# A change to a kernel

A Trainium2 kernel in raw Bass. Each change is traced through the code before it is run; then its result is given, and at the end why.

## The inputs

From the reference program:

~~~python
kernel_name = 'mk_dlrm_tower_d1_rec_r8_702ea5'
~~~

The reference program's inputs, by name, type and shape:

~~~text
r_dense_x: float32 [2048, 128]
ids: int32 [2048, 26]
tbl_0: float32 [1250, 128]
tbl_1: float32 [12500, 128]
tbl_2: float32 [1250, 128]
tbl_3: float32 [125000, 128]
tbl_4: float32 [1250, 128]
tbl_5: float32 [1250, 128]
tbl_6: float32 [1000, 128]
tbl_7: float32 [1000, 128]
tbl_8: float32 [12500, 128]
tbl_9: float32 [1000, 128]
tbl_10: float32 [1000, 128]
tbl_11: float32 [1000, 128]
tbl_12: float32 [1000, 128]
tbl_13: float32 [1250, 128]
tbl_14: float32 [12500, 128]
tbl_15: float32 [1000, 128]
tbl_16: float32 [1000, 128]
tbl_17: float32 [12500, 128]
tbl_18: float32 [12500, 128]
tbl_19: float32 [1000, 128]
tbl_20: float32 [12500, 128]
tbl_21: float32 [1250, 128]
tbl_22: float32 [1000, 128]
tbl_23: float32 [1250, 128]
tbl_24: float32 [1250, 128]
tbl_25: float32 [12500, 128]
W_top1: float32 [479, 512]
b_top1: float32 [512]
W_top2: float32 [512, 256]
b_top2: float32 [256]
W_top3: float32 [256, 1]
~~~

## The kernel

This version passes the check below.

~~~python
from contextlib import ExitStack
import concourse.bass as bass
from concourse import mybir
F32 = mybir.dt.float32
F32R = mybir.dt.float32r
I32 = mybir.dt.int32
I16 = mybir.dt.int16
ALU = mybir.AluOpType
ACT = mybir.ActivationFunctionType
B, D, F = 2048, 128, 26
NF = F + 1
H1, H2 = 512, 256
P = 128
TILE = P
STEP = 2 * TILE
TILES, STEPS = B // TILE, B // STEP
N1, N2 = H1 // P, H2 // P
OH_FIELDS = (6, 7, 9, 10, 11, 12, 15, 16, 19, 22)
OH_ROWS = 1000
NOH = len(OH_FIELDS)
KT = -(-OH_ROWS // P)
KB = 1
UNIT = 2
UNITS = NOH // UNIT
FILLS = KT // KB
BUFS = 12
RUNS, RUN, PITCH = 3, 171, 172
FILL = RUNS * RUN
assert UNIT * STEP <= FILL and RUN < PITCH
GATHERED = tuple(f for f in range(F) if f not in OH_FIELDS)
NG = len(GATHERED)
NV = NG + 1
SLOT_OF = (F,) + GATHERED + OH_FIELDS
QF = 4
NQ = NG // QF
assert NOH % UNIT == 0 and KT % KB == 0 and NG % QF == 0
FIRST_UNITS = 3
FIRST_NQ = NQ + 1
RING = 8
assert UNIT * (UNITS - FIRST_UNITS) == QF
S4, SM, HALF_P = 4, 2, 64
GROUPS = TILE // S4
BANKG = 8
GBANKS = GROUPS // BANKG
GCOLS = SM * NF
DQ, DB = 4, 3
LAST_D = DQ * DB + 1
LAST_N = NF // DB
KZ = DQ * NF + LAST_N
ROW_J = NF + LAST_D
Z_DMAS = DQ + DB
WRAP = NF - LAST_D
TURN_DMAS = 2 * S4
assert NF * (NF - 1) // 2 == NF * LAST_D and LAST_N * DB == NF and KZ <= P
def units_of(t):
    return UNITS if t else FIRST_UNITS
def quads_of(tile):
    return NQ if tile > 1 else FIRST_NQ
def quad_at(tile, k):
    return NQ * tile + min(tile, 2) + k
def quad_slot(k):
    return 1 + QF * k if k < NQ else NV + UNIT * FIRST_UNITS
def chunk_rows(k):
    return min(P, OH_ROWS - P * k)
def tower_kernel(nc, x, ids_g, ids_oh, gathered, oh_tables, w1_pairs, w1_dense, w2, w3, b1, b2, out):
    ctx = ExitStack()
    with ctx:
        sb = lambda name, shape, dt=F32: ctx.enter_context(nc.sbuf_tensor(name, shape, dt))
        ps = lambda name, shape: ctx.enter_context(nc.psum_tensor(name, shape, F32))
        sem = lambda name: ctx.enter_context(nc.semaphore(name))
        ident = sb("ident", [P, P])
        row_i = sb("row_i", [P, KT], I32)
        row_of = sb("row_of", [P, KT])
        tab = sb("tab", [P, NOH, 2, KT, D], F32R)
        NSTAGE = 11
        with nc.sbuf_tensor("stage", [P, NSTAGE, 512], F32) as stage:
            pass
        w1_sb = sb("w1_sb", [P, DB + 1, H1])
        w2_sb = sb("w2_sb", [P, N1, H2])
        z = [sb(f"z{e}", [P, 2, S4, DB, GROUPS]) for e in range(2)]
        h1 = sb("h1", [P, N1, STEP])
        w3_sb = sb("w3_sb", [P, N2])
        b1_sb = sb("b1_sb", [P, N1])
        b2_sb = sb("b2_sb", [P, N2])
        idx = sb("idx", [P, quad_at(TILES, 0), QF], I32)
        xs = [sb(f"xs{e}", [P, STEP]) for e in range(2)]
        rows = [sb(f"rows{r}", [P, QF, D]) for r in range(RING)]
        ids_b = sb("ids_b", [P, UNITS, RUNS, PITCH], I16)
        onehot = [sb(f"onehot{r}", [P, FILL + 1], F32R) for r in range(BUFS)]
        emb = [sb(f"emb{e}", [P, STEP, NF]) for e in range(2)]
        gram = sb("gram", [P, SM, NF, GROUPS])
        h2 = sb("h2", [P, N2, STEP])
        y_sb = sb("y_sb", [HALF_P + 1, TILE])
        turn = [nc.dram_tensor(f"turn{u}", (S4 * NF, ROW_J * GROUPS), F32) for u in range(2)]
        ps_t = [ps(f"ps_t{i}", [P, QF, TILE]) for i in range(2)]
        ps_g = [ps(f"ps_g{i}", [P, 512]) for i in range(2)]
        ps_o = [ps(f"ps_o{i}", [P, UNIT, STEP]) for i in range(2)]
        ps_l = [ps(f"ps_l{i}", [P, 2, STEP]) for i in range(2)]
        consts_made = sem("consts_made")
        row_made = sem("row_made")
        small_in = sem("small_in")
        idx_in = [sem(f"idx_in{i}") for i in range(2)]
        ids_in = [sem(f"ids_in{o}") for o in range(UNITS)]
        x_in = [sem(f"x_in{u}") for u in range(2)]
        x_kept = sem("x_kept")
        rows_in = [sem(f"rows_in{r}") for r in range(RING)]
        chunk_in = [sem(f"chunk_in{r}") for r in range(NSTAGE)]
        chunk_h = sem("chunk_h")
        chunk_l = sem("chunk_l")
        gram_zeroed = sem("gram_zeroed")
        onehot_made = sem("onehot_made")
        onehot_used = sem("onehot_used")
        unit_kept = sem("unit_kept")
        quad_turned = sem("quad_turned")
        quad_kept = sem("quad_kept")
        gram_done = sem("gram_done")
        gram_kept = [sem(f"gram_kept{h}") for h in range(2)]
        turn_out = [sem(f"turn_out{u}") for u in range(2)]
        z_in = [sem(f"z_in{u}") for u in range(2)]
        weights_in = sem("weights_in")
        w1_done = sem("w1_done")
        w1_tail = sem("w1_tail")
        h1_made = sem("h1_made")
        w2_done = sem("w2_done")
        h2_made = sem("h2_made")
        w3_done = sem("w3_done")
        y_made = sem("y_made")
        y_out = sem("y_out")
        block = ctx.enter_context(nc.Block())
        f32 = lambda ap: ap.bitcast(F32)
        chunks = []
        for n in range(NOH):
            for ks in (range(0, KT // 2), range(KT // 2, KT)):
                chunks.append((n, ks))
        NCHUNKS = len(chunks)
        LOADS = [sum(1 for k in ks if chunk_rows(k) < P) + 1 for n, ks in chunks]
        def stage_of(c):
            return stage[:, c % NSTAGE, :]
        def chunk_count(c):
            return 16 * sum(LOADS[b] for b in range(c + 1) if b % NSTAGE == c % NSTAGE)
        def chunk_parts(c):
            n, ks = chunks[c]
            at = stage_of(c)
            full = [k for k in ks if chunk_rows(k) == P]
            at = at.rearrange("p (k d) -> p k d", d=D)
            a, b = full[0], full[-1] + 1
            pieces = [(oh_tables[n][P * a:P * b, :].rearrange("(k p) d -> p k d", p=P), at[:, 0:b - a, :],
                       tab[:, n, 0, a:b, :], tab[:, n, 1, a:b, :])]
            for k in ks:
                r = chunk_rows(k)
                if r < P:
                    pieces.append((oh_tables[n][P * k:P * k + r, :], at[0:r, k - a, :],
                                   tab[0:r, n, 0, k, :], tab[0:r, n, 1, k, :]))
            return pieces
        def unit_at(t, o):
            return t * UNITS + o - (UNITS - FIRST_UNITS if t else 0)
        def fill_at(t, o, h):
            return unit_at(t, o) * FILLS + h
        def ids_loaded(t, o):
            return 16 * (t + (o < FIRST_UNITS))
        def by_vector(e, a, b, c0, c1):
            return emb[e][:, c0:c1, a:b]
        def x_of(t):
            return emb[t % 2][:].rearrange("p (u g s) f -> p u s g f", u=2, s=S4)[:, :, :, :, 0]
        def strip_at(s):
            return HALF_P * (s // SM) + NF * (s % SM), s % SM
        def strip_out(u, s):
            p, c = strip_at(s)
            to = turn[u].ap().rearrange("(s i) n -> s i n", s=S4)
            own = gram[p:p + NF, c].rearrange("p j g -> p (j g)")
            wrap = gram[p + WRAP:p + NF, c].rearrange("p j g -> p (j g)")
            return [(own, to[s, :, 0:NF * GROUPS]), (wrap[:, 0:LAST_D * GROUPS], to[s, WRAP:, NF * GROUPS:])]
        def z_back(tile):
            row = ROW_J * GROUPS
            u, e = tile % 2, tile // 2 % 2
            to = z[e][:, u].rearrange("p s d g -> p s (d g)")
            return [(bass.AP(turn[u], (DB * q + 1) * GROUPS, [[row + GROUPS, NF], [NF * row, S4], [1, DB * GROUPS]]),
                     to[NF * q:NF * (q + 1), :, :]) for q in range(DQ)] + [
                    (bass.AP(turn[u], LAST_D * GROUPS + LAST_N * blk * (row + GROUPS),
                             [[row + GROUPS, LAST_N], [NF * row, S4], [1, GROUPS]]),
                     z[e][DQ * NF:KZ, u, :, blk, :]) for blk in range(DB)]
        def tail_chunk(u, n):
            if u == 0:
                return ps_o[0][:].rearrange("p a b -> p (a b)")[:, TILE * n:TILE * (n + 1)]
            return (ps_o[1], ps_t[0])[n // 2][:, n % 2, 0:TILE]
        def gram_of(h):
            return gram[0:P].rearrange("p s j g -> p (s j) g")[:, :, BANKG * h:BANKG * (h + 1)]
        def products_of(h):
            return ps_g[h % 2][0:P, 0:BANKG * GCOLS].rearrange("p (g c) -> p c g", c=GCOLS)
        @block.gpsimd
        def _(pool):
            nc.gpsimd.memset(ident[:], 0.0).then_inc(consts_made, 1)
            nc.gpsimd.iota(row_i[:], pattern=[[P, KT]], base=0, channel_multiplier=1).then_inc(consts_made, 1)
            pool.wait_ge(consts_made, 2)
            nc.gpsimd.affine_select(out=ident[:], in_=ident[:], compare_op=ALU.not_equal, fill=1.0, base=0,
                                    pattern=[[-1, P]], channel_multiplier=1).then_inc(consts_made, 1)
            def gather(tile, k):
                m = quad_at(tile, k)
                if m >= RING:
                    pool.wait_ge(quad_turned, m - RING + 1)
                for i in range(QF):
                    f = SLOT_OF[quad_slot(k) + i]
                    nc.gpsimd.indirect_dma_start(
                        out=rows[m % RING][:, i, :], out_offset=None,
                        in_=gathered[GATHERED.index(f)] if f in GATHERED else oh_tables[OH_FIELDS.index(f)],
                        in_offset=bass.IndirectOffsetOnAxis(ap=idx[:, m, i:i + 1], axis=0),
                    ).then_inc(rows_in[m % RING], 16)
            for tile in range(TILES):
                if tile < 2:
                    pool.wait_ge(idx_in[tile], 16)
                for k in range(quads_of(tile)):
                    gather(tile, k)
        @block.sync
        def _(sp):
            def load_x(t):
                if t >= 2:
                    sp.wait_ge(w1_done, 2 * (t - 1))
                sp.dma_start(xs[t % 2][:], x[t]).then_inc(x_in[t % 2], 16)
            def load_ids(t, o):
                if t and o < units_of(t - 1):
                    sp.wait_ge(onehot_made, fill_at(t - 1, o, FILLS - 1) + 1)
                sp.dma_start(ids_b[:, o], ids_oh[t, o].partition_broadcast(P)).then_inc(ids_in[o], 16)
            def load_chunk(c):
                if c >= NSTAGE:
                    sp.wait_ge(chunk_l, c - NSTAGE + 1)
                for src, at, _, _ in chunk_parts(c):
                    sp.dma_start(at, src).then_inc(chunk_in[c % NSTAGE], 16)
            def load_weights():
                sp.dma_start(w1_sb[0:KZ, 0:DB, :], w1_pairs).then_inc(weights_in, 16)
                sp.dma_start(w1_sb[:, DB, :], w1_dense).then_inc(weights_in, 16)
                sp.dma_start(w2_sb[:], w2).then_inc(weights_in, 16)
            def spread(tile):
                u = tile % 2
                for h in range(2):
                    sp.wait_ge(gram_kept[h], GBANKS // 2 * (tile + 1))
                if tile >= 2:
                    sp.wait_ge(z_in[u], Z_DMAS * 16 * (tile // 2))
                for s in range(S4 // 2 if tile == TILES - 1 else S4):
                    for src, to in strip_out(u, s):
                        sp.dma_start(to, src).then_inc(turn_out[u], 16)
            def fetch_z(tile):
                u = tile % 2
                t = tile // 2
                if t >= 2:
                    sp.wait_ge(w1_done, 2 * (t - 1))
                sp.wait_ge(turn_out[u], TURN_DMAS * 16 * (tile // 2 + 1))
                for src, to in z_back(tile)[:DQ] if tile == TILES - 1 else z_back(tile):
                    sp.dma_start(to, src).then_inc(z_in[u], 16)
            def store_y(t):
                sp.wait_ge(y_made, t + 1)
                for u in range(2):
                    sp.dma_start(out.rearrange("b o -> o b")[:, STEP * t + TILE * u:STEP * t + TILE * (u + 1)],
                                 y_sb[HALF_P * u:HALF_P * u + 1, :]).then_inc(y_out, 16)
            def store_tail(u):
                sp.wait_ge(y_made, STEPS + u)
                a = STEP * (STEPS - 1) + TILE * u
                sp.dma_start(out.rearrange("b o -> o b")[:, a:a + TILE], y_sb[HALF_P * u:HALF_P * u + 1, :]).then_inc(y_out, 16)
            sp.dma_start(idx[:, 0:FIRST_NQ, :], ids_g[:, 0:FIRST_NQ, :]).then_inc(idx_in[0], 16)
            for c in range(4):
                load_chunk(c)
            sp.dma_start(idx[:, FIRST_NQ:, :], ids_g[:, FIRST_NQ:, :]).then_inc(idx_in[1], 16)
            load_x(0)
            for c in range(4, NCHUNKS):
                load_chunk(c)
                if c == NCHUNKS - 4:
                    for o in range(UNITS):
                        load_ids(1, o)
            load_x(1)
            spread(0)
            sp.wait_ge(chunk_l, NCHUNKS)
            fetch_z(0)
            load_weights()
            for o in range(UNITS):
                load_ids(2, o)
            for t in range(1, STEPS):
                spread(2 * t - 1)
                fetch_z(2 * t - 1)
                if t + 2 < STEPS:
                    load_ids(t + 2, 0)
                    load_ids(t + 2, 1)
                    load_ids(t + 2, 2)
                spread(2 * t)
                fetch_z(2 * t)
                if t + 1 < STEPS:
                    load_x(t + 1)
                if t + 2 < STEPS:
                    load_ids(t + 2, 3)
                    load_ids(t + 2, 4)
                if t + 1 < STEPS:
                    store_y(t - 1)
            spread(TILES - 1)
            fetch_z(TILES - 1)
            store_y(STEPS - 2)
            store_tail(0)
            store_tail(1)
            sp.wait_ge(y_out, 32 * STEPS)
        @block.scalar
        def _(act):
            def chunk(c):
                act.wait_ge(chunk_in[c % NSTAGE], chunk_count(c))
                for _, at, hi, _ in chunk_parts(c):
                    last = nc.scalar.copy(hi, at)
                last.then_inc(chunk_h, 1)
            def keep_unit(t, o):
                n = unit_at(t, o)
                act.wait_ge(onehot_used, fill_at(t, o, FILLS - 1) + 1)
                a = NV + UNIT * o
                nc.scalar.copy(by_vector(t % 2, a, a + UNIT, 0, STEP), ps_o[n % 2][:].rearrange("p f b -> p b f")).then_inc(unit_kept, 1)
            def keep_quad(tile, k):
                m = quad_at(tile, k)
                a, b = quad_slot(k), quad_slot(k) + QF
                cols = TILE * (tile % 2)
                act.wait_ge(quad_turned, m + 1)
                nc.scalar.copy(by_vector(tile // 2 % 2, a, b, cols, cols + TILE), ps_t[m % 2][:, 0:b - a, :].rearrange("p f b -> p b f")
                               ).then_inc(quad_kept, 1)
            def keep_gram(tile):
                if tile:
                    act.wait_ge(turn_out[(tile - 1) % 2], TURN_DMAS * 16 * ((tile + 1) // 2))
                for h in range(1, GBANKS, 2):
                    act.wait_ge(gram_done, GBANKS * tile + h + 1)
                    nc.scalar.copy(gram_of(h), products_of(h)).then_inc(gram_kept[h % 2], 1)
            def layer1(t, bank):
                act.wait_ge(w1_done, 2 * t + bank + 1)
                for i in range(2):
                    n = 2 * bank + i
                    nc.scalar.activation(h1[:, n, :], ps_l[bank][:, i, :], ACT.Relu, bias=b1_sb[:, n:n + 1]
                                         ).then_inc(h1_made, 1)
            def layer2(t):
                act.wait_ge(w2_done, t + 1)
                if t:
                    act.wait_ge(w3_done, t)
                for n in range(N2):
                    last = nc.scalar.activation(h2[:, n, :], ps_l[0][:, n, :], ACT.Relu, bias=b2_sb[:, n:n + 1])
                last.then_inc(h2_made, 1)
            def tail_layer1(u):
                for half in range(2):
                    act.wait_ge(w1_tail, 2 * u + (half if u else 1) + 1)
                    for n in range(2 * half, 2 * half + 2):
                        nc.scalar.activation(h1[:, n, TILE * u:TILE * (u + 1)], tail_chunk(u, n), ACT.Relu,
                                             bias=b1_sb[:, n:n + 1]).then_inc(h1_made, 1)
            def tail_layer2(u):
                act.wait_ge(w2_done, STEPS + u)
                act.wait_ge(w3_done, STEPS - 1 + u)
                for n in range(N2):
                    last = nc.scalar.activation(h2[:, n, TILE * u:TILE * (u + 1)], ps_l[0][:, n, TILE * u:TILE * (u + 1)],
                                                ACT.Relu, bias=b2_sb[:, n:n + 1])
                last.then_inc(h2_made, 1)
            def keep_x(t):
                act.wait_ge(x_in[t % 2], 16 * (t // 2 + 1))
                nc.scalar.copy(x_of(t), xs[t % 2][:].rearrange("p (u s g) -> p u s g", s=S4, g=GROUPS)).then_inc(x_kept, 1)
            for o in range(FIRST_UNITS):
                act.dma_start(ids_b[:, o], ids_oh[0, o].partition_broadcast(P)).then_inc(ids_in[o], 16)
            for dst, src in ((b1_sb, b1), (b2_sb, b2), (w3_sb, w3)):
                act.dma_start(dst[:], src).then_inc(small_in, 16)
            def chunks_to(a, b):
                for c in range(a, b):
                    chunk(c)
            chunks_to(0, 6)
            keep_x(0)
            chunks_to(6, 8)
            keep_unit(0, 0)
            keep_quad(0, 0)
            chunks_to(8, 12)
            keep_unit(0, 1)
            keep_quad(0, 1)
            chunks_to(12, 16)
            keep_unit(0, 2)
            keep_quad(0, 2)
            keep_quad(0, 3)
            chunks_to(16, NCHUNKS)
            keep_quad(0, 4)
            keep_gram(0)
            keep_unit(1, 0)
            keep_quad(1, 0)
            keep_unit(1, 1)
            keep_quad(1, 1)
            keep_unit(1, 2)
            keep_quad(1, 2)
            keep_unit(1, 3)
            keep_quad(1, 3)
            keep_unit(1, 4)
            keep_quad(1, 4)
            keep_gram(1)
            act.wait_ge(small_in, 48)
            for t in range(1, STEPS - 1):
                a, b = 2 * t, 2 * t + 1
                keep_x(t)
                keep_quad(a, 0)
                keep_unit(t + 1, 0)
                keep_quad(a, 1)
                keep_unit(t + 1, 1)
                keep_quad(a, 2)
                keep_unit(t + 1, 2)
                keep_quad(a, 3)
                layer1(t - 1, 0)
                keep_gram(a)
                keep_quad(b, 0)
                layer1(t - 1, 1)
                keep_quad(b, 1)
                keep_unit(t + 1, 3)
                keep_quad(b, 2)
                layer2(t - 1)
                keep_unit(t + 1, 4)
                keep_quad(b, 3)
                keep_gram(b)
            t, a, b = STEPS - 1, TILES - 2, TILES - 1
            keep_x(t)
            for k in range(NQ):
                keep_quad(a, k)
            keep_gram(a)
            layer1(t - 1, 0)
            layer1(t - 1, 1)
            keep_quad(b, 0)
            keep_quad(b, 1)
            layer2(t - 1)
            keep_quad(b, 2)
            keep_quad(b, 3)
            keep_gram(b)
            for h in range(2):
                act.wait_ge(gram_kept[h], GBANKS // 2 * TILES)
            act.wait_ge(z_in[1], Z_DMAS * 16 * (STEPS - 1))
            for s in range(S4 // 2, S4):
                for src, to in strip_out(1, s):
                    act.dma_start(to, src).then_inc(turn_out[1], 16)
            tail_layer1(0)
            act.wait_ge(turn_out[1], TURN_DMAS * 16 * STEPS)
            for src, to in z_back(TILES - 1)[DQ:]:
                act.dma_start(to, src).then_inc(z_in[1], 16)
            tail_layer2(0)
            tail_layer1(1)
            tail_layer2(1)
        @block.vector
        def _(dve):
            def chunk(c):
                dve.wait_ge(chunk_h, c + 1)
                for _, at, hi, lo in chunk_parts(c):
                    last = nc.vector.tensor_tensor(lo, at, f32(hi), ALU.subtract)
                last.then_inc(chunk_l, 1)
            def make(t, o, h):
                n = fill_at(t, o, h)
                if h == 0:
                    dve.wait_ge(ids_in[o], ids_loaded(t, o))
                if n >= BUFS:
                    dve.wait_ge(onehot_used, n - BUFS + 1)
                r = chunk_rows(h)
                nc.vector.tensor_scalar(onehot[n % BUFS][0:r, 0:FILL].rearrange("p (a b) -> p a b", a=RUNS),
                                        ids_b[0:r, o, :, 0:RUN], row_of[0:r, h:h + 1], None, ALU.is_equal
                                        ).then_inc(onehot_made, 1)
            def makes(t, first, end):
                if t < STEPS:
                    for n in range(first, end):
                        make(t, n // FILLS, n % FILLS)
            def keep_gram(tile):
                if tile:
                    dve.wait_ge(turn_out[(tile - 1) % 2], TURN_DMAS * 16 * ((tile + 1) // 2))
                for h in range(0, GBANKS, 2):
                    dve.wait_ge(gram_done, GBANKS * tile + h + 1)
                    nc.vector.tensor_copy(gram_of(h), products_of(h)).then_inc(gram_kept[h % 2], 1)
            def keep_y(t):
                dve.wait_ge(w3_done, t + 1)
                if t:
                    dve.wait_ge(y_out, 32 * t)
                for u in range(2):
                    last = by_item(u)
                last.then_inc(y_made, 1)
            def by_item(u):
                p = HALF_P * u
                return nc.vector.tensor_copy(y_sb[p:p + 1, :].rearrange("p (g s) -> p s g", s=S4),
                                             ps_l[1][p:p + 1, 0, 0:TILE].rearrange("p (s g) -> p s g", s=S4))
            def keep_tail(u):
                dve.wait_ge(w3_done, STEPS + u)
                if u == 0:
                    dve.wait_ge(y_out, 32 * (STEPS - 1))
                by_item(u).then_inc(y_made, 1)
            dve.wait_ge(consts_made, 2)
            nc.vector.tensor_copy(row_of[:], row_i[:]).then_inc(row_made, 1)
            for i in range(2):
                nc.vector.memset(ps_g[i][:], 0.0).then_inc(gram_zeroed, 1)
            dve.wait_ge(row_made, 1)
            per = NCHUNKS // UNITS
            ALL = UNITS * FILLS
            makes(0, 0, FILLS)
            for c in range(per):
                chunk(c)
            for c in range(per, per * FIRST_UNITS):
                n = FILLS // per * c
                makes(0, n, n + FILLS // per)
                chunk(c)
            makes(1, 0, FILLS)
            keep_gram(0)
            for c in range(per * FIRST_UNITS, per * (FIRST_UNITS + 1)):
                chunk(c)
            makes(1, FILLS, 2 * FILLS)
            for c in range(per * (FIRST_UNITS + 1), NCHUNKS):
                chunk(c)
            makes(1, 2 * FILLS, ALL)
            keep_gram(1)
            makes(2, 0, BUFS)
            for t in range(1, STEPS - 1):
                a, b = 2 * t, 2 * t + 1
                makes(t + 1, BUFS, 4 * FILLS)
                keep_gram(a)
                makes(t + 1, 4 * FILLS, ALL)
                makes(t + 2, 0, FILLS)
                keep_y(t - 1)
                keep_gram(b)
                makes(t + 2, FILLS, BUFS)
            t, a, b = STEPS - 1, TILES - 2, TILES - 1
            keep_gram(a)
            keep_gram(b)
            keep_y(t - 1)
            keep_tail(0)
            keep_tail(1)
        @block.tensor
        def _(pe):
            def unit(t, o):
                n = unit_at(t, o)
                if n >= 2:
                    pe.wait_ge(unit_kept, n - 1)
                if t < 2:
                    pe.wait_ge(chunk_l, 2 * UNIT * (o + 1))
                for h in range(FILLS):
                    m = fill_at(t, o, h)
                    pe.wait_ge(onehot_made, m + 1)
                    for i in range(KB):
                        k = KB * h + i
                        r = chunk_rows(k)
                        for j in range(UNIT):
                            for part in range(2):
                                last = nc.tensor.matmul(
                                    ps_o[n % 2][:, j, :], tab[0:r, UNIT * o + j, part, k, :],
                                    onehot[m % BUFS][0:r, STEP * j:STEP * (j + 1)], start=(k, j, part) == (0, 0, 0),
                                    stop=(k, j, part) == (KT - 1, UNIT - 1, 1), skip_group_check=True)
                    last.then_inc(onehot_used, 1)
            def quad(tile, k):
                m = quad_at(tile, k)
                if m >= 2:
                    pe.wait_ge(quad_kept, m - 1)
                pe.wait_ge(rows_in[m % RING], 16 * QF * (m // RING + 1))
                for i in range(QF):
                    last = nc.tensor.transpose(ps_t[m % 2][:, i, :], rows[m % RING][:, i, :], ident[:])
                last.then_inc(quad_turned, 1)
            def products(tile):
                t, cols = tile // 2, TILE * (tile % 2)
                pe.wait_ge(quad_kept, quad_at(tile + 1, 0))
                pe.wait_ge(unit_kept, unit_at(t + 1, 0))
                pe.wait_ge(x_kept, t + 1)
                for h in range(GBANKS):
                    if tile or h >= 2:
                        pe.wait_ge(gram_kept[h % 2], (GBANKS * tile + h) // 2)
                    for g in range(BANKG):
                        b = cols + S4 * (BANKG * h + g)
                        for q in range(S4 // SM):
                            v = emb[t % 2][:, b + SM * q:b + SM * (q + 1), :].rearrange("p b f -> p (b f)")
                            last = nc.tensor.matmul(ps_g[h % 2][HALF_P * q:HALF_P * q + GCOLS, GCOLS * g:GCOLS * (g + 1)],
                                                    v, v, start=True, stop=True)
                    last.then_inc(gram_done, 1)
            def w1_part(n, blk):
                return w1_sb[0:P if blk == DB else KZ, blk, P * n:P * (n + 1)]
            def z_part(t, blk, a, b):
                return z[t % 2][0:KZ, a:b, :, blk, :].rearrange("p u s g -> p (u s) g")
            def layer1(t, bank):
                if bank == 0:
                    for u in range(2):
                        pe.wait_ge(z_in[u], Z_DMAS * 16 * (t + 1))
                    if t:
                        pe.wait_ge(h2_made, t)
                    else:
                        pe.wait_ge(weights_in, 48)
                elif t:
                    pe.wait_ge(y_made, t)
                for i in range(2):
                    for blk in range(DB):
                        nc.tensor.matmul(ps_l[bank][:, i, :], w1_part(2 * bank + i, blk), z_part(t, blk, 0, 2),
                                         start=blk == 0, stop=False)
                    last = nc.tensor.matmul(ps_l[bank][:, i, :], w1_part(2 * bank + i, DB), xs[t % 2][:],
                                            start=False, stop=True)
                last.then_inc(w1_done, 1)
            def tail_x(u):
                for n in range(N1):
                    nc.tensor.matmul(tail_chunk(u, n), w1_part(n, DB), xs[(STEPS - 1) % 2][:, TILE * u:TILE * (u + 1)],
                                     start=n == 0 or (u, n) == (1, 2), stop=False, skip_group_check=True)
            def tail_z(u):
                pe.wait_ge(z_in[u], Z_DMAS * 16 * STEPS)
                for n in range(N1):
                    for blk in range(DB):
                        last = nc.tensor.matmul(tail_chunk(u, n), w1_part(n, blk), z_part(STEPS - 1, blk, u, u + 1),
                                                start=False, stop=blk == DB - 1, skip_group_check=True)
                    if n % 2:
                        last.then_inc(w1_tail, 1)
            def layer2(t):
                for c in range(N1):
                    pe.wait_ge(h1_made, N1 * t + max(c + 1, 2))
                    for n in range(N2):
                        last = nc.tensor.matmul(ps_l[0][:, n, :], w2_sb[:, c, P * n:P * (n + 1)], h1[:, c, :],
                                                start=(c, n) == (0, 0), stop=(c, n) == (N1 - 1, N2 - 1),
                                                skip_group_check=True)
                last.then_inc(w2_done, 1)
            def tail_layer2(u):
                pe.wait_ge(h2_made, STEPS - 1 + u)
                cols = slice(TILE * u, TILE * (u + 1))
                for c in range(N1):
                    pe.wait_ge(h1_made, N1 * (STEPS - 1 + u) + c + 1)
                    for n in range(N2):
                        last = nc.tensor.matmul(ps_l[0][:, n, cols], w2_sb[:, c, P * n:P * (n + 1)], h1[:, c, cols],
                                                start=(c, n) == (0, 0), stop=(c, n) == (N1 - 1, N2 - 1),
                                                skip_group_check=True)
                last.then_inc(w2_done, 1)
            def outputs(us):
                for n in range(N2):
                    for u in us:
                        last = nc.tensor.matmul(ps_l[1][HALF_P * u:HALF_P * u + 1, 0, 0:TILE], w3_sb[:, n:n + 1],
                                                h2[:, n, TILE * u:TILE * (u + 1)], start=n == 0, stop=n == N2 - 1,
                                                skip_group_check=True)
                last.then_inc(w3_done, 1)
            def layer3(t):
                pe.wait_ge(h2_made, t + 1)
                outputs(range(2))
            def tail_layer3(u):
                pe.wait_ge(h2_made, STEPS + u)
                pe.wait_ge(y_made, STEPS - 1 + u)
                outputs([u])
            pe.wait_ge(consts_made, 3)
            pe.wait_ge(gram_zeroed, 2)
            unit(0, 0)
            quad(0, 0)
            unit(0, 1)
            quad(0, 1)
            unit(0, 2)
            quad(0, 2)
            quad(0, 3)
            quad(0, 4)
            products(0)
            unit(1, 0)
            quad(1, 0)
            unit(1, 1)
            quad(1, 1)
            unit(1, 2)
            quad(1, 2)
            unit(1, 3)
            quad(1, 3)
            unit(1, 4)
            quad(1, 4)
            products(1)
            pe.wait_ge(small_in, 48)
            for t in range(1, STEPS - 1):
                a, b = 2 * t, 2 * t + 1
                quad(a, 0)
                unit(t + 1, 0)
                quad(a, 1)
                unit(t + 1, 1)
                quad(a, 2)
                unit(t + 1, 2)
                quad(a, 3)
                layer1(t - 1, 0)
                products(a)
                quad(b, 0)
                layer1(t - 1, 1)
                quad(b, 1)
                unit(t + 1, 3)
                quad(b, 2)
                layer2(t - 1)
                unit(t + 1, 4)
                quad(b, 3)
                layer3(t - 1)
                products(b)
            t, a, b = STEPS - 1, TILES - 2, TILES - 1
            for k in range(NQ):
                quad(a, k)
            products(a)
            layer1(t - 1, 0)
            layer1(t - 1, 1)
            quad(b, 0)
            quad(b, 1)
            layer2(t - 1)
            quad(b, 2)
            quad(b, 3)
            products(b)
            layer3(t - 1)
            tail_x(0)
            tail_z(0)
            tail_x(1)
            tail_layer2(0)
            tail_z(1)
            tail_layer3(0)
            tail_layer2(1)
            tail_layer3(1)
def kernel(**inputs):
    import numpy as np
    import concourse.bacc as bacc
    from concourse.bass_utils import run_bass_kernel_spmd
    arrays = {name: np.ascontiguousarray(a) for name, a in inputs.items()}
    ids = arrays.pop("ids")
    assert ids.dtype == np.int32 and max(OH_ROWS, 1) < 1 << 15
    low = ids.view(np.int16).reshape(B, F, 2)[:, list(OH_FIELDS), 0]
    low = low.reshape(STEPS, STEP, NOH).transpose(0, 2, 1).reshape(STEPS, UNITS, UNIT * STEP)
    low = np.pad(low, ((0, 0), (0, 0), (0, FILL - UNIT * STEP))).reshape(STEPS, UNITS, RUNS, RUN)
    arrays["ids_oh"] = np.ascontiguousarray(np.pad(low, ((0, 0), (0, 0), (0, 0), (0, PITCH - RUN))))
    quads = [(tile, k) for tile in range(TILES) for k in range(quads_of(tile))]
    arrays["ids_g"] = np.ascontiguousarray(np.stack(
        [ids[TILE * tile:TILE * (tile + 1), list(SLOT_OF[quad_slot(k):quad_slot(k) + QF])] for tile, k in quads], axis=1))
    x = arrays.pop("r_dense_x").reshape(STEPS, 2, GROUPS, S4, D)
    arrays["x"] = np.ascontiguousarray(x.transpose(0, 4, 1, 3, 2).reshape(STEPS, D, STEP))
    w1 = arrays.pop("W_top1")
    pairs = NF * (NF - 1) // 2
    row = np.zeros((NF, NF), np.int64)
    a, b = np.triu_indices(NF, k=1)
    row[a, b] = row[b, a] = np.arange(pairs)
    vec = np.array(SLOT_OF)
    laid = np.zeros((KZ, DB, H1), w1.dtype)
    for blk in range(DB):
        for q in range(DQ):
            i = np.arange(NF)
            laid[q * NF + i, blk] = w1[row[vec[i], vec[(i + DB * q + blk + 1) % NF]]]
        i = LAST_N * blk + np.arange(LAST_N)
        laid[DQ * NF:, blk] = w1[row[vec[i], vec[(i + LAST_D) % NF]]]
    arrays["w1_pairs"] = laid
    arrays["w1_dense"] = np.ascontiguousarray(w1[pairs:])
    arrays["w2"] = np.ascontiguousarray(arrays.pop("W_top2").reshape(N1, P, H2).transpose(1, 0, 2))
    arrays["w3"] = np.ascontiguousarray(arrays.pop("W_top3").reshape(N2, P).T)
    arrays["b1"] = np.ascontiguousarray(arrays.pop("b_top1").reshape(N1, P).T)
    arrays["b2"] = np.ascontiguousarray(arrays.pop("b_top2").reshape(N2, P).T)
    nc = bacc.Bacc("TRN2", target_bir_lowering=False, num_devices=1, dynamic_dma_scratch_size=8192)
    ap = {name: nc.dram_tensor(name, a.shape, mybir.dt.from_np(a.dtype), kind="ExternalInput").ap()
          for name, a in arrays.items()}
    out = nc.dram_tensor("y", (B, 1), F32, kind="ExternalOutput").ap()
    tower_kernel(nc, ap["x"], ap["ids_g"], ap["ids_oh"], [ap[f"tbl_{f}"] for f in GATHERED],
                 [ap[f"tbl_{f}"] for f in OH_FIELDS], ap["w1_pairs"], ap["w1_dense"],
                 ap["w2"], ap["w3"], ap["b1"], ap["b2"], out)
    return run_bass_kernel_spmd(nc, [arrays], core_ids=[0]).results[0]["y"]
~~~

## The check

Each version is built for the chip and then run in the instruction-level simulator with its race detector on. The run must end, and the outputs must be finite and agree with the reference within bounds. A version can fail by a data race, a semaphore race, a deadlock, NaN or inf, wrong values, a read of memory that it has not written, or a refusal by the build. The simulator fills memory that was never written with NaN and refuses most reads of bytes that still belong to an earlier tile.

## Change 1, to the kernel above

~~~diff
--- before.py
+++ after.py
@@ -71,6 +71,7 @@
         ident = sb("ident", [P, P])
         row_i = sb("row_i", [P, KT], I32)
         row_of = sb("row_of", [P, KT])
+        last_row = sb("last_row", [P, 1])
         tab = sb("tab", [P, NOH, 2, KT, D], F32R)
         NSTAGE = 11
         with nc.sbuf_tensor("stage", [P, NSTAGE, 512], F32) as stage:
@@ -109,6 +110,7 @@
         chunk_l = sem("chunk_l")
         gram_zeroed = sem("gram_zeroed")
         onehot_made = sem("onehot_made")
+        onehot_act = sem("onehot_act")
         onehot_used = sem("onehot_used")
         unit_kept = sem("unit_kept")
         quad_turned = sem("quad_turned")
@@ -156,6 +158,8 @@
             return t * UNITS + o - (UNITS - FIRST_UNITS if t else 0)
         def fill_at(t, o, h):
             return unit_at(t, o) * FILLS + h
+        def made_by(t, o, h):
+            return unit_at(t, o) * (FILLS - 1) + h + 1
         def ids_loaded(t, o):
             return 16 * (t + (o < FIRST_UNITS))
         def by_vector(e, a, b, c0, c1):
@@ -218,7 +222,8 @@
                 sp.dma_start(xs[t % 2][:], x[t]).then_inc(x_in[t % 2], 16)
             def load_ids(t, o):
                 if t and o < units_of(t - 1):
-                    sp.wait_ge(onehot_made, fill_at(t - 1, o, FILLS - 1) + 1)
+                    sp.wait_ge(onehot_made, made_by(t - 1, o, FILLS - 2))
+                    sp.wait_ge(onehot_act, unit_at(t - 1, o) + 1)
                 sp.dma_start(ids_b[:, o], ids_oh[t, o].partition_broadcast(P)).then_inc(ids_in[o], 16)
             def load_chunk(c):
                 if c >= NSTAGE:
@@ -352,33 +357,54 @@
                 act.dma_start(ids_b[:, o], ids_oh[0, o].partition_broadcast(P)).then_inc(ids_in[o], 16)
             for dst, src in ((b1_sb, b1), (b2_sb, b2), (w3_sb, w3)):
                 act.dma_start(dst[:], src).then_inc(small_in, 16)
+            def make(t, o):
+                if t >= STEPS:
+                    return
+                n, r = fill_at(t, o, FILLS - 1), chunk_rows(KT - 1)
+                act.wait_ge(ids_in[o], ids_loaded(t, o))
+                if n >= BUFS:
+                    act.wait_ge(onehot_used, n - BUFS + 1)
+                to = onehot[n % BUFS][0:r, 0:FILL]
+                nc.scalar.activation(to.rearrange("p (a b) -> p a b", a=RUNS), ids_b[0:r, o, :, 0:RUN], ACT.Abs, bias=last_row[0:r])
+                nc.scalar.activation(to, f32(to), ACT.Relu, bias=1.0, scale=-1.0).then_inc(onehot_act, 1)
             def chunks_to(a, b):
                 for c in range(a, b):
                     chunk(c)
+            act.wait_ge(row_made, 2)
+            make(0, 0)
             chunks_to(0, 6)
             keep_x(0)
+            make(0, 1)
             chunks_to(6, 8)
             keep_unit(0, 0)
+            make(0, 2)
             keep_quad(0, 0)
             chunks_to(8, 12)
             keep_unit(0, 1)
+            make(1, 0)
             keep_quad(0, 1)
             chunks_to(12, 16)
             keep_unit(0, 2)
+            make(1, 1)
             keep_quad(0, 2)
             keep_quad(0, 3)
             chunks_to(16, NCHUNKS)
             keep_quad(0, 4)
             keep_gram(0)
             keep_unit(1, 0)
+            make(1, 2)
             keep_quad(1, 0)
             keep_unit(1, 1)
+            make(1, 3)
             keep_quad(1, 1)
             keep_unit(1, 2)
+            make(1, 4)
             keep_quad(1, 2)
             keep_unit(1, 3)
+            make(2, 0)
             keep_quad(1, 3)
             keep_unit(1, 4)
+            make(2, 1)
             keep_quad(1, 4)
             keep_gram(1)
             act.wait_ge(small_in, 48)
@@ -387,10 +413,13 @@
                 keep_x(t)
                 keep_quad(a, 0)
                 keep_unit(t + 1, 0)
+                make(t + 1, 2)
                 keep_quad(a, 1)
                 keep_unit(t + 1, 1)
+                make(t + 1, 3)
                 keep_quad(a, 2)
                 keep_unit(t + 1, 2)
+                make(t + 1, 4)
                 keep_quad(a, 3)
                 layer1(t - 1, 0)
                 keep_gram(a)
@@ -398,9 +427,11 @@
                 layer1(t - 1, 1)
                 keep_quad(b, 1)
                 keep_unit(t + 1, 3)
+                make(t + 2, 0)
                 keep_quad(b, 2)
                 layer2(t - 1)
                 keep_unit(t + 1, 4)
+                make(t + 2, 1)
                 keep_quad(b, 3)
                 keep_gram(b)
             t, a, b = STEPS - 1, TILES - 2, TILES - 1
@@ -438,6 +469,8 @@
                 last.then_inc(chunk_l, 1)
             def make(t, o, h):
                 n = fill_at(t, o, h)
+                if h == FILLS - 1:
+                    return
                 if h == 0:
                     dve.wait_ge(ids_in[o], ids_loaded(t, o))
                 if n >= BUFS:
@@ -477,6 +510,7 @@
             for i in range(2):
                 nc.vector.memset(ps_g[i][:], 0.0).then_inc(gram_zeroed, 1)
             dve.wait_ge(row_made, 1)
+            nc.vector.tensor_scalar(last_row[:], row_of[:, KT - 1:KT], -1.0, None, ALU.mult).then_inc(row_made, 1)
             per = NCHUNKS // UNITS
             ALL = UNITS * FILLS
             makes(0, 0, FILLS)
@@ -521,7 +555,10 @@
                     pe.wait_ge(chunk_l, 2 * UNIT * (o + 1))
                 for h in range(FILLS):
                     m = fill_at(t, o, h)
-                    pe.wait_ge(onehot_made, m + 1)
+                    if h < FILLS - 1:
+                        pe.wait_ge(onehot_made, made_by(t, o, h))
+                    else:
+                        pe.wait_ge(onehot_act, unit_at(t, o) + 1)
                     for i in range(KB):
                         k = KB * h + i
                         r = chunk_rows(k)
~~~

### Trace

1. Hunks in order.
- New SBUF tensor `last_row` [128, 1] fp32.
- New semaphore `onehot_act`.
- `made_by(t, o, h)` = `unit_at * 7 + h + 1`, since FILLS = 8.
- SP `load_ids`: waits on `onehot_made` at `made_by(t-1, o, 6)` and on `onehot_act` at `unit_at(t-1, o) + 1`.
- ScalarE `make(t, o)`: waits on `ids_in[o]` and `onehot_used`, then Abs from `ids_b` with bias `last_row` into `onehot[n % 12]`, then Relu in place, incrementing `onehot_act`. One `act.wait_ge(row_made, 2)`; calls placed through the prologue.
- Loop: `make(t+1, 2..4)` and `make(t+2, 0..1)`.
- VectorE `make` returns at h = 7.
- VectorE writes `last_row = -row_of[:, 7]` and increments `row_made`.
- TensorE `unit` waits on `onehot_made` for h < 7 and on `onehot_act` for h = 7.

2. Constants. KT = 8, FILL = 513, `chunk_rows(7)` = 1000 - 896 = 104. `unit_at(0, o)` = o for o = 0..2, `unit_at(1, o)` = 3 + o, `unit_at(t, o)` = 5t + o - 2. The last unit is `unit_at(7, 4)` = 37. ScalarE's fill is n = 8u + 7.

3. `last_row`. VectorE runs `tensor_copy(row_of[:], row_i[:]).then_inc(row_made, 1)`, then `dve.wait_ge(row_made, 1)`, then the multiply, which raises `row_made` to 2. The read of `row_of` is behind the wait. Could `row_made >= 1` be met by the second increment? That instruction is issued after the wait, so no. ScalarE waits for 2 before `make(0, 0)`. All 128 partitions are written and 104 are read, so the bias is written and ordered before use.

4. Values. Partition p holds `row_of[p, 7]` = 896 + p. Abs gives |id - (896 + p)|. Relu with scale -1 and bias 1 gives 1 at distance 0 and 0 at every integer distance of 1 or more. That equals `is_equal`. The intermediate is an integer below 1000 stored in an F32R tile; how F32R storage rounds such values the Trainium skill does not say, but 0 stays 0 and distances of 1 or more stay at 1 or more under any ordinary rounding. The arithmetic is right if the Relu sees the Abs result.

5. Operands. The Abs output is [104, 3, 171] and the input `ids_b[0:r, o, :, 0:RUN]` is [104, 3, 171] int16 in SBUF. The bias is a [104, 1] fp32 pointer. The Trainium skill, "ScalarE: Activation LUTs", lists abs and relu as fillers in every table set, so no missing function arises. Whether ACTIVATE takes an int16 input the Trainium skill does not say; no refusal follows from the printed lines. Space grows by one small tensor, so no sum is formed.

6. Order of increments. Does `onehot_act` count units in order? ScalarE calls (0,0), (0,1), (0,2), (1,0)..(1,4), (2,0), (2,1), giving u = 0..9. Trip t = 1 adds (2,2), (2,3), (2,4), (3,0), (3,1), u = 10..14. Trip t = 6 adds (7,2..4), u = 35..37, and `make(8, ·)` returns. The count reaches 38, and TensorE's last wait is 37 + 1. VectorE makes 7 fills a unit in unit order: `made_by(1, 0, 0)` = 22, after 21 fills of step 0. The counts agree, and each semaphore has one producing engine.

7. Deadlock over `onehot_used`? `make` of unit u waits for `onehot_used >= 8u - 4`, which is fill 8u - 5, h = 3 of unit u - 1.
- `make(0, 1)`: n = 15, needs 4. TensorE `unit(0, 0)` needs `chunk_l >= 4`; ScalarE has done chunks 0..5 and VectorE does chunks 0..3 right after `makes(0, 0, 8)`. Met.
- `make(0, 2)`: needs 12, inside `unit(0, 1)`, which needs `chunk_l >= 8`; chunks 6 and 7 precede it on ScalarE. `quad(0, 0)` has m = 0 and no `quad_kept` wait. VectorE fills 8..15 need `onehot_used` up to 3 or 4. Met.
- `make(1, 0)`: needs 20, inside `unit(0, 2)`: `chunk_l >= 12`, `unit_kept >= 1`, fill 23 from `make(0, 2)`. It also needs `ids_in[0] >= 32`, from `load_ids(1, 0)`, issued after `load_chunk(16)`, which waits `chunk_l >= 6`, and after `onehot_act >= 1`. Met. `load_ids(1, 2)` waits `onehot_act >= 3` and `onehot_made >= 21`; VectorE's fills of unit 2 interleave with chunks 8..11, all loaded before chunk 16. Met.
- `make(1, 1)`: needs 28, inside `unit(1, 0)`, which TensorE issues after `quad(0, 2)`, `quad(0, 3)`, `quad(0, 4)` and `products(0)`. `quad(0, 4)` has m = 4 and waits `quad_kept >= 3`. The third increment comes from `keep_quad(0, 2)`, which ScalarE now issues after `make(1, 1)`. `products(0)` further waits `quad_kept >= 5`. ScalarE stops at `make(1, 1)` with `quad_kept` = 2; TensorE passes `quad(0, 3)` (needs 2) and stops at `quad(0, 4)`. Checking the number: `unit_at(1, 1)` = 4, n = 39, 39 - 12 + 1 = 28. After `unit(0, 2)` `onehot_used` is 24. The cycle is closed, and the deadlock is certain if the run gets that far.

8. The two ScalarE instructions in `make`. Abs writes `onehot[7][0:104, 0:513]` for (0,0) and carries no increment. The next instruction reads the same bytes through `f32(to)` and overwrites them, with no wait between the two. Does program order on ScalarE close this? The Trainium skill, "VectorE: DVE Perf Modes", reports that a same-engine read after write with no semaphore reads stale data on trn2, names a ScalarE case too, and says the vendor's compiler treats such a pair as needing a semaphore. The passing code guards the same pattern elsewhere: `dve.wait_ge(row_made, 1)` and `act.wait_ge(gram_kept[h], ...)`. Here no line does. The pair is a read after write that nothing orders, and it is issued at `make(0, 0)`, ScalarE's first compute work.

9. Remaining accesses. `load_ids` overwrites `ids_b[:, o]` after `onehot_act >= u + 1`; that increment sits on the Relu, the instruction after the Abs that reads `ids_b`. Reuse of slot n % 12 by either engine waits on `onehot_used`, which follows TensorE's wait on the producer, so that chain holds. The removed VectorE fill took only its own `onehot_used` wait with it.

10. Weighing. Two faults stand. The deadlock of step 7 is certain on every schedule, but it is reached only after three units and several quads have run. The unordered Abs-to-Relu pair of step 8 is also issued on every schedule and comes far earlier, at `make(0, 0)`. With the race detector on, the race is expected to be reported first; should that pair go unflagged, the run would end in the deadlock at `make(1, 1)`.

Verdict before the run: it fails with a data race (chance of passing: 2 in 100).

### Result

The version failed with a data race.

~~~text
RaceCondition: Single-core race (core 0)
READ(onehot7) without proper synchronization with prior op WRITE(onehot7) which is Activation instruction #7, but this READ is only synchronized with Activation instructions through #0.
Prior Instruction I-1415 : ACT Activation wait:S[ids_in0]>=16 out=[dt.float32r@onehot7_set:[[514, 104], [1, 513]]] in=[dt.int16@ids_b_set:[[2580, 104], [172, 3], [1, 171]], dt.float32@last_row_set:[[1, 104], [1, 1]], 1, 0] func=ActivationFunctionType.Abs 
Current Instruction I-1416 : ACT Activation out=[dt.float32r@onehot7_set:[[514, 104], [1, 513]]] in=[dt.float32@onehot7_set:[[514, 104], [1, 513]], 1, -1, 0] func=ActivationFunctionType.Relu  update:S[onehot_act]++1
~~~

## Trying a fix

Step 8 found it: the Relu, I-1416, reads `onehot7` with no wait on the Abs, I-1415, Activation #7; synchronization reaches only #0. A counted wait must join them. Step 7's cycle at `make(1, 1)` recurs at `make(2, 1)`, `make(t + 1, 4)` and `make(t + 2, 1)`; all four move.

~~~diff
--- before.py
+++ after.py
@@ -111,4 +111,5 @@
         gram_zeroed = sem("gram_zeroed")
         onehot_made = sem("onehot_made")
+        onehot_abs = sem("onehot_abs")
         onehot_act = sem("onehot_act")
         onehot_used = sem("onehot_used")
@@ -366,5 +367,6 @@
                     act.wait_ge(onehot_used, n - BUFS + 1)
                 to = onehot[n % BUFS][0:r, 0:FILL]
-                nc.scalar.activation(to.rearrange("p (a b) -> p a b", a=RUNS), ids_b[0:r, o, :, 0:RUN], ACT.Abs, bias=last_row[0:r])
+                nc.scalar.activation(to.rearrange("p (a b) -> p a b", a=RUNS), ids_b[0:r, o, :, 0:RUN], ACT.Abs, bias=last_row[0:r]).then_inc(onehot_abs, 1)
+                act.wait_ge(onehot_abs, unit_at(t, o) + 1)
                 nc.scalar.activation(to, f32(to), ACT.Relu, bias=1.0, scale=-1.0).then_inc(onehot_act, 1)
             def chunks_to(a, b):
@@ -386,5 +388,4 @@
             chunks_to(12, 16)
             keep_unit(0, 2)
-            make(1, 1)
             keep_quad(0, 2)
             keep_quad(0, 3)
@@ -393,4 +394,5 @@
             keep_gram(0)
             keep_unit(1, 0)
+            make(1, 1)
             make(1, 2)
             keep_quad(1, 0)
@@ -405,7 +407,7 @@
             keep_quad(1, 3)
             keep_unit(1, 4)
-            make(2, 1)
             keep_quad(1, 4)
             keep_gram(1)
+            make(2, 1)
             act.wait_ge(small_in, 48)
             for t in range(1, STEPS - 1):
@@ -420,5 +422,4 @@
                 keep_quad(a, 2)
                 keep_unit(t + 1, 2)
-                make(t + 1, 4)
                 keep_quad(a, 3)
                 layer1(t - 1, 0)
@@ -428,11 +429,12 @@
                 keep_quad(b, 1)
                 keep_unit(t + 1, 3)
+                make(t + 1, 4)
                 make(t + 2, 0)
                 keep_quad(b, 2)
                 layer2(t - 1)
                 keep_unit(t + 1, 4)
-                make(t + 2, 1)
                 keep_quad(b, 3)
                 keep_gram(b)
+                make(t + 2, 1)
             t, a, b = STEPS - 1, TILES - 2, TILES - 1
             keep_x(t)
~~~

The Abs of unit u raises `onehot_abs` to u + 1 and the Relu waits for that count, so the pair is ordered. Each moved call now follows the copies that TensorE needs before it reaches the preceding unit's fourth fill. Unit order, and so every `onehot_act` count, is unchanged. The added risk is another wait cycle in the interleaving; retracing prologue and loop found none, so a pass is likely. Chance of passing: 88 in 100.

The patched version passed the check.

The run confirms that the race and every wait cycle are gone in the simulator; the patched version was not run on a chip. The counted wait cures the race. The four moves take wait cycles out of the code, but no run showed such a cycle and no move was tested alone. What is given up is the earlier place of four `make` calls; ScalarE still makes each unit's last fill.

## Why change 1 failed

In the check, a read must be synchronized with the earlier write even on one engine. Before the change one VectorE `tensor_scalar` made each fill, so there was no intermediate to read back. The Trainium skill, "VectorE: DVE Perf Modes", reports stale reads on trn2 for VectorE pairs and for a ScalarE accumulator output used as the next `scale`; harm from this in-place pair was not run on a chip.

The deadlock's rule, recounted from the code and never shown by a run: a wait must not stand ahead of work that the awaited engine needs before it can raise the count waited for. Step 7 found it once; three more places broke it. `make(2, 1)` needs `onehot_used >= 68`, inside `unit(2, 0)`, but `products(1)` comes first and needs `quad_kept >= 10`, whose tenth increment stands behind it in `keep_quad(1, 4)`. In the loop, `make(t + 1, 4)` stands before the `keep_quad(a, 3)` that `products(a)` needs, and `make(t + 2, 1)` before the `keep_quad(b, 3)` that `products(b)` needs.

The trace in hindsight. Step 8 decided it, and step 10 ranked the race ahead of the deadlock. Step 7 was right about `make(1, 1)` but stopped at the first cycle and missed three later ones.

Step 7 has one false line: "VectorE fills 8..15 need `onehot_used` up to 3 or 4". VectorE makes fills 8..14, and fill 14 needs 14 - 12 + 1 = 3. Its `make(1, 0)` line lists one condition too many: `onehot_used` reaches 20 at fill 19, so fill 23 is not needed for that wait. The deadlock numbers hold on recount (28 needed, 24 reached, `quad_kept` at 2).

Step 8's second example is not the same pattern: after `act.wait_ge(gram_kept[h], ...)` it is DMAs, issued from ScalarE's queue, that read `gram`. Its first example, `dve.wait_ge(row_made, 1)`, is the same pattern, and the finding stands.

The run settles step 5's doubt: the build accepted the int16 input. Step 4 rested on a guess about F32R rounding; the patched version keeps that arithmetic and agrees with the reference in the simulator only.

To carry over. When an instruction reads what an earlier one on the same engine wrote, as when a change replaces one instruction by two, check that a wait or an explicit drain before the read covers the completion of the write. When new waits enter an engine's program, check that none stands ahead of work that the awaited engine needs before it can raise the count waited for, and go on checking after the first cycle is found.
